# A change to a kernel

A Trainium2 kernel in Tile for eight cores. Each change is traced through the code before it is run; then its result is given, and at the end why.

## The reference

~~~python
import numpy as np
import jax
import jax.numpy as jnp
def _softmax(x, axis=-1):
    return jax.nn.softmax(x, axis=axis)
def _gelu(x):
    return jax.nn.gelu(x, approximate=True)
def _silu(x):
    return jax.nn.silu(x)
def _sigmoid(x):
    return jax.nn.sigmoid(x)
def _layernorm(x, axis=-1, eps=1e-05):
    m = jnp.mean(x, axis=axis, keepdims=True)
    v = jnp.var(x, axis=axis, keepdims=True)
    return (x - m) / jnp.sqrt(v + eps)
def _scatter_add(tgt, idx, src, axis=0):
    return tgt.at[idx].add(src)
def _segment_sum(src, seg, n):
    return jax.ops.segment_sum(src, seg, n)
kernel_name = 'mk_adaln_d1_jaxref_r4_0a29e5'
def setup_float32(seed: int=0):
    np.random.seed(seed)
    _w = jnp.asarray
    def _L0_attn_setup():
        import jax, jax.numpy as jnp
        import numpy as np
        B, C, L = (64, 128, 1024)
        key = jax.random.key(0)
        x = jax.random.normal(key, (B, C, L), dtype=jnp.float32)
        return {'x': x}
    _L0_attn_in = _L0_attn_setup()
    def _L0_ffn_setup():
        import jax, jax.numpy as jnp
        import numpy as np
        D_MODEL = 1024
        D_FF = 2752
        key = jax.random.key(0)
        k1, k2, k3, k4 = jax.random.split(key, 4)
        x = jax.random.normal(k1, (2, 512, D_MODEL), dtype=jnp.float32)
        W_gate = jax.random.normal(k2, (D_FF, D_MODEL), dtype=jnp.float32) * D_MODEL ** (-0.5)
        W_up = jax.random.normal(k3, (D_FF, D_MODEL), dtype=jnp.float32) * D_MODEL ** (-0.5)
        W_down = jax.random.normal(k4, (D_MODEL, D_FF), dtype=jnp.float32) * D_FF ** (-0.5)
        return {'x': x, 'W_gate': W_gate, 'W_up': W_up, 'W_down': W_down}
    _L0_ffn_in = _L0_ffn_setup()
    _L0_c = _w((lambda *s: np.random.randn(*s).astype(np.float32) * 0.05)(2, 1024))
    _L0_wmod = _w((lambda *s: np.random.randn(*s).astype(np.float32) * 0.05)(1024, 6 * 1024) * 1024 ** (-0.5))
    _d = {'L0_attn_x': _L0_attn_in['x'], 'L0_ffn_W_gate': _L0_ffn_in['W_gate'], 'L0_ffn_W_up': _L0_ffn_in['W_up'], 'L0_ffn_W_down': _L0_ffn_in['W_down'], 'L0_c': _L0_c, 'L0_wmod': _L0_wmod}
    _x0 = _d['L0_attn_x']
    _d['L0_attn_x'] = jax.random.normal(jax.random.fold_in(jax.random.key(0), 1), (2, 2048, 1024), dtype=_x0.dtype)
    del _x0
    return _d
def reference_float32(L0_attn_x, L0_ffn_W_gate, L0_ffn_W_up, L0_ffn_W_down, L0_c, L0_wmod):
    def _L0_attn_ref(x):
        import jax, jax.numpy as jnp
        import numpy as np
        B, C, L = (64, 128, 1024)
        b, c, l = x.shape
        q = jnp.transpose(x, (2, 0, 1))
        scale = jnp.asarray(c, x.dtype) ** 0.5
        scores = jnp.einsum('lnc,lmc->lnm', q, q) / scale
        prob = jax.nn.softmax(scores, axis=-1)
        msg = jnp.einsum('lnm,lmc->lnc', prob, q)
        return x + jnp.transpose(msg, (1, 2, 0))
    def _L0_ffn_ref(x, W_gate, W_up, W_down):
        import jax, jax.numpy as jnp
        import numpy as np
        D_MODEL = 1024
        D_FF = 2752
        out_shape = x.shape[:-1] + (W_down.shape[0],)
        xf = x.reshape(-1, x.shape[-1])
        up = jnp.einsum('td,fd->tf', xf, W_up)
        gate = jax.nn.silu(jnp.einsum('td,fd->tf', xf, W_gate))
        h = gate * up
        y = jnp.einsum('tf,df->td', h, W_down)
        return y.reshape(out_shape)
    x = L0_attn_x
    mod = (_silu(L0_c) @ L0_wmod).reshape(L0_c.shape[0], 6, 1, -1)
    sa, ca, ga, sb, cb, gb = (mod[:, 0], mod[:, 1], mod[:, 2], mod[:, 3], mod[:, 4], mod[:, 5])
    ga = (2 * (ga >= 0) - 1) * jnp.maximum(jnp.abs(ga), 0.25)
    gb = (2 * (gb >= 0) - 1) * jnp.maximum(jnp.abs(gb), 0.25)
    h = _layernorm(x, axis=-1) * (1 + ca) + sa
    x = x + ga * _L0_attn_ref(h)
    h = _layernorm(x, axis=-1) * (1 + cb) + sb
    x = x + gb * _L0_ffn_ref(h, L0_ffn_W_gate, L0_ffn_W_up, L0_ffn_W_down)
    return x
_drawn_inputs = setup_float32
def setup_float32(seed=0):
    import zlib
    import numpy as np
    out = dict(_drawn_inputs(seed))
    spreads = {}
    factors = {}
    for name, (base, spread) in spreads.items():
        noise = np.random.default_rng([zlib.crc32(name.encode()), seed]).standard_normal(out[name].shape)
        drawn = base * np.exp(spread * noise) if base else spread * noise
        out[name] = jnp.asarray(drawn.astype(out[name].dtype))
    for name, factor in factors.items():
        out[name] = (out[name] * factor).astype(out[name].dtype)
    return out
def setup_inputs():
    return {k: jnp.asarray(v).astype(jnp.bfloat16) for k, v in setup_float32(0).items()}
def reference(**inputs):
    out = reference_float32(**{k: v.astype(jnp.float32) for k, v in inputs.items()})
    return jax.tree.map(lambda v: v.astype(jnp.bfloat16), out)
~~~

## The kernel

This version passes the check below. Lines that stand in the diff are not repeated here, as marked.

~~~python
import numpy as np
import concourse.bass as bass
import concourse.tile as tile
from concourse import mybir
from concourse.masks import make_identity
ALL = ("core_a", "core_b", "hbm")
BF = mybir.dt.bfloat16
F32 = mybir.dt.float32
ACTF = mybir.ActivationFunctionType
ALU = mybir.AluOpType
GROUPS = [list(range(8))]
NB = 8
NJ = 21
LEFT = 64
CHUNKS = [[0, 1, 2, 3, 4], [5, 6, 7, 8, 9], [10, 11, 12, 13, 14], [15, 16, 17, 18, 19, 20, 21]]
WDCH = [list(range(0, 11)), list(range(11, 22))]
def input_shard_spec():
    return {
        "L0_attn_x": (None, ALL, None),
# ... lines 20 to 26 stand in the diff
    x_d = ins["L0_attn_x"]
    wg_d = ins["L0_ffn_W_gate"]
    wu_d = ins["L0_ffn_W_up"]
    wd_d = ins["L0_ffn_W_down"]
# ... lines 31 to 38 stand in the diff
    with big as big, per as per, wrk as wrk, tc.tile_pool(name="drp", bufs=1, space=bass.MemoryType.DRAM) as drp:
        A0 = 0
# ... lines 41 to 118 stand in the diff
            qaa = tl(big, [128, 2, 1024], BF, "qaa", offset=C0)
            qab = tl(big, [128, 2, 1024], BF, "qab", offset=C0 + 4096)
            qbb = tl(big, [128, 2, 1024], BF, "qbb", offset=C0 + 8192)
# ... lines 122 to 151 stand in the diff
                for j in CHUNKS[i]:
                    for w_sb in (wg_sb, wu_sb):
                        if j < NJ:
                            blocks.append((off, 128, w_sb[:, j * 128:(j + 1) * 128], ident[:]))
                            off += 128
                        else:
                            blocks.append((off, LEFT, w_sb[0:LEFT, NJ * 128:NJ * 128 + 128], ident[0:LEFT, 0:LEFT]))
# ... lines 159 to 165 stand in the diff
                    e = grp[-1][0] + grp[-1][1]
                    evac(stage[i][:, o0:e], pt[:, 0:e - o0])
            def transpose_wd(i):
# ... lines 169 to 175 stand in the diff
                            nc.tensor.transpose(pt[:, k, :], src, ident[:])
                        else:
                            nc.tensor.transpose(pt[0:LEFT, k, :], wd_sb[:, NJ * 128:2752], ident[:])
                    full = [j for j in grp if j < NJ]
                    evac(stage_d[i][:, g:g + len(full), :], pt[:, 0:len(full), :])
                    if len(full) < len(grp):
# ... lines 182 to 191 stand in the diff
                with tc.collective(replica_groups=GROUPS, shared_outs=[wgu[i][:] for i in idx], sems=len(idx), stream="w") as cc:
                    incs = []
                    for s, i in zip(cc.sems, idx):
# ... lines 195 to 275 stand in the diff
            T1 = tl(per, [128, 3, 8], F32, "T1")
            nc.vector.tensor_tensor(S3[:], Q[:, 0:3, :], K1[:], op=ALU.mult)
            nc.vector.tensor_tensor(S3[:], S3[:], K4[:], op=ALU.add)
            for q, K in ((3, K2), (4, K3)):
                nc.vector.tensor_tensor(T1[:], K[:], Q[:, q:q + 1, :].to_broadcast([128, 3, 8]), op=ALU.mult)
                nc.vector.tensor_tensor(S3[:], S3[:], T1[:], op=ALU.add)
            M = tl(per, [128, 2, 8], F32, "M")
            E = tl(per, [128, 2, 2, 8], F32, "E")
            nc.vector.tensor_tensor(M[:], S3[:, 0:2, :], S3[:, 1:3, :], op=ALU.max)
            nc.vector.tensor_tensor(E[:, 0], S3[:, 0:2, :], M[:], op=ALU.subtract)
            nc.vector.tensor_tensor(E[:, 1], S3[:, 1:3, :], M[:], op=ALU.subtract)
            nc.scalar.activation(E[:], E[:], ACTF.Exp, scale=float(2048.0 ** -0.5))
            nc.vector.tensor_tensor(M[:], E[:, 0], E[:, 1], op=ALU.add)
            nc.vector.reciprocal(M[:], M[:])
            nc.vector.tensor_tensor(M[:], M[:], g1[:], op=ALU.mult)
            kap = tl(per, [128, 2, 8], F32, "kap")
# ... lines 292 to 315 stand in the diff
                nc.vector.tensor_tensor(w[:], x1T[:, blk, :], mean[:], op=ALU.subtract)
# ... lines 317 to 325 stand in the diff
                for i, ch in enumerate(CHUNKS):
                    if j in ch:
                        return wgu[i], (j - ch[0]) * 256
            j = 0
            first = 3
            groups = [list(range(first))] + [[j] for j in range(first, NJ)]
            for grp in groups:
                pg = {}
                for j in grp:
                    pg[j] = (tl(ps, [128, 512], F32, "pg", tag="mm", bufs=6), tl(ps, [128, 512], F32, "pu", tag="mm", bufs=6))
                for r in range(NB):
                    for j in grp:
                        wt, o = wcol(j)
                        nc.tensor.matmul(pg[j][0][:], wt[:, r, o:o + 128], h2[:, r, :], start=(r == 0), stop=(r == 7))
                        nc.tensor.matmul(pg[j][1][:], wt[:, r, o + 128:o + 256], h2[:, r, :], start=(r == 0), stop=(r == 7))
                for j in grp:
                    sg = tl(wrk, [128, 512], BF, "sg", tag="t512", bufs=5)
                    nc.scalar.activation(sg[:], pg[j][0][:], ACTF.Silu)
                    nc.vector.tensor_tensor(actv[:, j, :], pg[j][1][:], sg[:], op=ALU.mult)
            wt, o = wcol(21)
            pl = tl(ps, [128, 512], F32, "pl", tag="mm", bufs=6)
            for r in range(NB):
                nc.tensor.matmul(pl[:], wt[:, r, o:o + 128], h2[:, r, :], start=(r == 0), stop=(r == 7))
            sg = tl(wrk, [128, 512], BF, "sg", tag="t512", bufs=5)
            up = tl(wrk, [64, 512], BF, "up", tag="up", bufs=1)
            nc.scalar.activation(sg[0:64, :], pl[0:64, :], ACTF.Silu)
            nc.scalar.copy(up[:], pl[64:128, :])
            nc.vector.tensor_tensor(actv[0:64, 21, :], up[:], sg[0:64, :], op=ALU.mult)
            wd = [tl(big, [128, 8, 11, 128], BF, f"wd{i}", offset=A0 + 22528 * i) for i in range(2)]
            with tc.collective(replica_groups=GROUPS, shared_outs=[wd[0][:], wd[1][:]], sems=2, stream="w") as cc:
                incs = []
                for i in range(2):
                    incs.append(cc.remote_dma_broadcast_einops(
                        wd[i][:].rearrange("p r a b -> p r (a b)"), stage_d[i][:].rearrange("p a b -> p (a b)"),
                        remote_sem=cc.sems[i], repeat="R p f -> S p R f"))
                for i in range(2):
                    cc.wait_inc(cc.sems[i], incs[i], acquire=[wd[i][:]])
            x1k = tl(big, [128, 4, 1024], BF, "x1k", offset=D0)
            for t in range(4):
                pt = tl(ps, [128, 1024], BF, "ptx", tag="tr", bufs=2)
# ... lines 366 to 376 stand in the diff
            nc.vector.tensor_copy(g2r[:], pgt[:])
            gbd = drp.tile([2, 1024], F32, name="gbd")
            nc.sync.dma_start(gbd[:].rearrange("b (k p) -> (b k) p", p=128), g2r[:])
            for b in range(2):
                nc.sync.dma_start(gb[:, b, :], gbd[b:b + 1, :].to_broadcast([128, 1024]))
            for t in range(4):
                b = t // 2
                ob = tl(wrk, [128, 1024], BF, "ob", tag="ob", bufs=2)
                for h in range(2):
                    po = tl(ps, [128, 512], F32, "po", tag="mm", bufs=6)
                    for j in range(22):
                        kk = 128 if j < NJ else LEFT
                        nc.tensor.matmul(po[:], actv[0:kk, j, t * 128:(t + 1) * 128],
                                         wd[j // 11][0:kk, 4 * h:4 * h + 4, j % 11, :], start=(j == 0), stop=(j == 21))
                    tmp = tl(wrk, [128, 512], BF, "tmp", tag="t512", bufs=5)
                    nc.vector.tensor_tensor(tmp[:], po[:], gb[:, b, 512 * h:512 * (h + 1)], op=ALU.mult)
                    nc.vector.tensor_tensor(ob[:, 512 * h:512 * (h + 1)], tmp[:], x1k[:, t, 512 * h:512 * (h + 1)], op=ALU.add)
                rec = tl(big, [128, 8, 1024], BF, f"rec{t}", offset=B0 + 16384 * (t % 2))
                with tc.collective(replica_groups=GROUPS, shared_outs=[rec[:]], sems=1, stream="o") as cc:
                    inc = cc.remote_dma_broadcast_einops(rec[:], ob[:], remote_sem=cc.sems[0], repeat="R p f -> S p R f")
                    cc.wait_inc(cc.sems[0], inc, acquire=[rec[:]])
                nc.sync.dma_start(
                    out[b].rearrange("(r t p) d -> t p r d", r=8, t=2)[t % 2], rec[:])
~~~

## The check

Each version is built for the chip and then run in the instruction-level simulator with its race detector on. The run must end, and the outputs must be finite and agree with the reference within bounds. A version can fail by a data race, a semaphore race, a deadlock, NaN or inf, wrong values, a read of memory that it has not written, or a refusal by the build. The simulator fills memory that was never written with NaN and refuses most reads of bytes that still belong to an earlier tile. Tile gives a tile its slot at its first write; tiles of one tag take their slots in the order in which the code first writes them, while other ready work may be reordered; a deadlock over slots is found when the kernel is built.

## Change 1, to the kernel above

~~~diff
--- before.py
+++ after.py
@@ -20,7 +20,6 @@
         "L0_ffn_W_gate": (None, ALL),
         "L0_ffn_W_up": (None, ALL),
         "L0_ffn_W_down": (ALL, None),
-        "L0_wmod": (None, ALL),
     }
 def kernel(tc, ins, outs):
     nc = tc.nc
@@ -31,8 +30,8 @@
     c_d = ins["L0_c"]
     wm_d = ins["L0_wmod"]
     out = outs[0]
-    sel_d = nc.inline_tensor(np.tile(np.eye(5, dtype=np.float32), (8, 1)), name="sel_tab")
-    id16_d = nc.inline_tensor(np.kron(np.eye(8), np.tile(np.eye(2), (2, 1))).astype(np.float32), name="id16_tab")
+    sel_d = nc.inline_tensor(np.tile(np.eye(4, dtype=np.float32), (8, 1)), name="sel_tab")
+    hl_d = nc.inline_tensor(np.kron(np.eye(8), np.tile(np.eye(2), (2, 1))).astype(np.float32), name="hl_tab")
     big = tc.tile_pool(name="big", bufs=1)
     per = tc.tile_pool(name="per", bufs=1)
     wrk = tc.tile_pool(name="wrk", bufs=3)
@@ -41,78 +40,92 @@
         B0 = 45056
         C0 = B0 + 47104
         D0 = C0 + 22528
+        E0 = D0 + 11264
         def tl(pool, shape, dt, name, **k):
             return pool.tile(shape, dt, name=name, **k)
         ch_cols = [sum(256 if j < NJ else 128 for j in ch) for ch in CHUNKS]
         ch_off = [A0, A0 + 20480, B0, B0 + 20480]
+        nc.scalar.preload_act_table_set("natural_log_exp_and_others")
         c_sb = tl(per, [16, 128], BF, "c_sb")
         nc.scalar.dma_start(c_sb[:], c_d[:, :].rearrange("b (k p) -> (b k) p", p=128))
+        sel = tl(per, [32, 4], F32, "sel")
+        hl = tl(per, [32, 16], F32, "hl")
+        nc.scalar.dma_start(sel[:], sel_d[:, :])
+        nc.scalar.dma_start(hl[:], hl_d[:, :])
+        pid = nc.sync.partition_id()
         xs = tl(big, [128, 4, 1024], BF, "xs", offset=B0)
-        for b in range(2):
-            for t in range(2):
-                nc.sync.dma_start(xs[:, b * 2 + t, :], x_d[b, t * 128:(t + 1) * 128, :])
-        wm = tl(big, [128, 8, 768], BF, "wm", offset=B0 + 8192)
-        for h in range(2):
-            nc.scalar.dma_start(
-                wm[:, 4 * h:4 * h + 4, :],
-                wm_d[512 * h:512 * (h + 1), :].rearrange("(k p) c -> p k c", p=128))
-        sel = tl(per, [40, 5], F32, "sel")
-        id16 = tl(per, [32, 16], F32, "id16")
-        nc.scalar.dma_start(sel[:], sel_d[:, :])
-        nc.scalar.dma_start(id16[:], id16_d[:, :])
-        ident = tl(per, [128, 128], BF, "ident")
-        make_identity(nc, ident[:])
-        oh = tl(per, [128, 5, 5], BF, "oh")
-        nc.vector.memset(oh[:], 0.0)
-        for q in range(5):
-            nc.vector.memset(oh[:, q, q:q + 1], 1.0)
-        ones = tl(per, [128, 128], BF, "ones")
-        nc.vector.memset(ones[:], 1.0 / 1024.0)
+        xorder = [0, 2, 1, 3]
+        for i in xorder:
+            nc.sync.dma_start(xs[:, i, :], x_d[i // 2, (i % 2) * 128:(i % 2 + 1) * 128, :])
+        wm = [tl(big, [128, 8, 384], BF, f"wm{h}", offset=B0 + 8192 + 6144 * h) for h in range(2)]
+        def load_wm(h):
+            for u in range(2):
+                nc.sync.dma_start(
+                    wm[h][:, 4 * u:4 * u + 4, :],
+                    wm_d[512 * u:512 * (u + 1), bass.ds(pid * 384 + 3072 * h, 384)].rearrange("(k p) c -> p k c", p=128))
         wg_sb = tl(big, [128, NJ * 128 + 128], BF, "wg_sb", offset=D0)
         wu_sb = tl(big, [128, NJ * 128 + 128], BF, "wu_sb", offset=D0 + 5632)
         wd_sb = tl(per, [128, 2752], BF, "wd_sb")
+        def load_gu(j0, j1):
+            for w_sb, w_d in ((wg_sb, wg_d), (wu_sb, wu_d)):
+                v = w_d[0:NJ * 128, :].rearrange("(p j) d -> p j d", j=NJ)
+                nc.sync.dma_start(w_sb[:, j0 * 128:j1 * 128].rearrange("p (j d) -> p j d", d=128), v[:, j0:j1, :])
+        load_wm(0)
+        load_gu(0, 5)
+        load_wm(1)
+        load_gu(5, NJ)
         for w_sb, w_d in ((wg_sb, wg_d), (wu_sb, wu_d)):
-            nc.sync.dma_start(
-                w_sb[:, 0:NJ * 128],
-                w_d[0:NJ * 128, :].rearrange("(p j) d -> p (j d)", j=NJ))
             nc.sync.dma_start(w_sb[0:LEFT, NJ * 128:NJ * 128 + 128], w_d[NJ * 128:2752, :])
         nc.sync.dma_start(wd_sb[:], wd_d[:, :])
+        ident = tl(per, [128, 128], BF, "ident")
+        make_identity(nc, ident[:])
+        oh = tl(per, [128, 32], BF, "oh")
+        nc.vector.memset(oh[:], 0.0)
+        nc.vector.memset(oh[:, 0:1], 1.0)
+        ones = tl(per, [128, 128], BF, "ones")
+        nc.vector.memset(ones[:], 1.0 / 1024.0)
+        epst = tl(per, [128, 1], F32, "epst")
+        nc.vector.memset(epst[:], 1e-5)
+        stage = [tl(per, [128, ch_cols[i]], BF, f"stage{i}") for i in range(4)]
+        stage_d = [tl(per, [128, 11, 128], BF, f"stage_d{i}") for i in range(2)]
         psA = tc.tile_pool(name="psA", bufs=1, space=bass.MemoryType.PSUM)
         with psA as ps:
-            th = tl(per, [16, 128], F32, "th")
-            nc.scalar.activation(th[:], c_sb[:], ACTF.Exp, scale=-1.0)
+            def trt(shape, dt, name):
+                return tl(ps, shape, dt, name, tag="tr", bufs=2)
+            def rowt(name):
+                return tl(ps, [128, 512], F32, name, tag="row", bufs=2)
+            ps_c = trt([128, 16], BF, "ps_c")
+            nc.tensor.transpose(ps_c[:], c_sb[:], ident[0:16, 0:16])
+            cT = tl(per, [128, 16], F32, "cT")
+            th = tl(per, [128, 16], F32, "th")
+            scT = tl(per, [128, 2, 16], BF, "scT")
+            nc.vector.tensor_copy(cT[:], ps_c[:])
+            nc.scalar.activation(th[:], cT[:], ACTF.Exp, scale=-1.0)
             nc.vector.tensor_scalar(th[:], th[:], 1.0, None, op0=ALU.add)
             nc.vector.reciprocal(th[:], th[:])
-            nc.vector.tensor_tensor(th[:], th[:], c_sb[:], op=ALU.mult)
-            sc = tl(per, [16, 2, 128], BF, "sc")
-            nc.vector.tensor_copy(sc[:, 0, :], th[:])
-            nc.vector.tensor_tensor(sc[:, 1, :], th[:], sc[:, 0, :], op=ALU.subtract)
-            ps_sc = tl(ps, [128, 2, 16], BF, "ps_sc", tag="tr", bufs=2)
-            for u in range(2):
-                nc.tensor.transpose(ps_sc[:, u, :], sc[:, u, :], ident[0:16, 0:16])
-            scT = tl(per, [128, 4, 8], BF, "scT")
-            nc.vector.tensor_copy(scT[:].rearrange("p b k -> p (b k)"), ps_sc[:].rearrange("p b k -> p (b k)"))
-            ps_mod = tl(ps, [4, 1024], F32, "ps_mod", tag="row", bufs=1)
-            for k in range(8):
-                nc.tensor.matmul(ps_mod[:, 0:512], scT[:, :, k], wm[:, k, 0:512], start=(k == 0), stop=(k == 7))
-                nc.tensor.matmul(ps_mod[:, 512:768], scT[:, :, k], wm[:, k, 512:768], start=(k == 0), stop=(k == 7))
-            modrow = tl(per, [4, 768], F32, "modrow")
-            nc.scalar.copy(modrow[:], ps_mod[:, 0:768])
-            modG = tl(per, [32, 768], F32, "modG")
-            with tc.collective(replica_groups=GROUPS, shared_outs=[modG[:]], sems=1, stream="mod") as cc:
-                inc = cc.remote_dma_broadcast_einops(modG[:], modrow[:], remote_sem=cc.sems[0], repeat="R b f -> S (R b) f")
-                cc.wait_inc(cc.sems[0], inc, acquire=[modG[:]])
+            nc.vector.tensor_tensor(th[:], th[:], cT[:], op=ALU.mult)
+            nc.vector.tensor_copy(scT[:, 0, :], th[:])
+            nc.vector.tensor_tensor(scT[:, 1, :], th[:], scT[:, 0, :], op=ALU.subtract)
+            scv = scT[:].rearrange("p u (b k) -> p (u b) k", k=8)
             z = tl(big, [128, 4, 1024], BF, "z", offset=B0 + 20480)
-            epst = tl(per, [128, 1], F32, "epst")
-            nc.vector.memset(epst[:], 1e-5)
             mv = tl(per, [128, 4, 2], F32, "mv")
             rs = tl(per, [128, 4], F32, "rs")
-            for i in range(4):
-                st = tl(wrk, [128, 2, 6], F32, "st", tag="st")
-                for h in range(2):
-                    nc.vector.bn_stats(st[:, h, :], xs[:, i, 512 * h:512 * (h + 1)])
-                nc.vector.bn_aggr(mv[:, i, :], st[:].rearrange("p a b -> p (a b)"))
-                nc.scalar.activation(rs[:, i:i + 1], mv[:, i, 1:2], ACTF.Ln, bias=epst[:])
+            junk = tl(big, [128, 1024], BF, "junk", offset=C0 + 20480)
+            nm = tl(per, [128, 2], F32, "nm")
+            for n, i in enumerate(xorder):
+                if n == 2:
+                    nc.scalar.activation(junk[:], xs[:, i, :], ACTF.Copy, accum_out=nm[:, 0:1])
+                    nc.vector.tensor_scalar(mv[:, i, 0:1], nm[:, 0:1], 1.0 / 1024.0, None, op0=ALU.mult)
+                    nc.vector.tensor_scalar(nm[:, 1:2], nm[:, 0:1], -1.0 / 1024.0, None, op0=ALU.mult)
+                    nc.scalar.activation(junk[:], xs[:, i, :], ACTF.Square, bias=nm[:, 1:2], accum_out=mv[:, i, 1:2])
+                    sc = 1.0 / 1024.0
+                else:
+                    st = tl(wrk, [128, 2, 6], F32, "st", tag="st")
+                    for h in range(2):
+                        nc.vector.bn_stats(st[:, h, :], xs[:, i, 512 * h:512 * (h + 1)])
+                    nc.vector.bn_aggr(mv[:, i, :], st[:].rearrange("p a b -> p (a b)"))
+                    sc = 1.0
+                nc.scalar.activation(rs[:, i:i + 1], mv[:, i, 1:2], ACTF.Ln, bias=epst[:], scale=sc)
                 nc.scalar.activation(rs[:, i:i + 1], rs[:, i:i + 1], ACTF.Exp, scale=-0.5)
                 nc.vector.tensor_scalar(z[:, i, :], xs[:, i, :], mv[:, i, 0:1], rs[:, i:i + 1],
                                         op0=ALU.subtract, op1=ALU.mult)
@@ -122,30 +135,123 @@
             for t in range(2):
                 nc.scalar.activation(qaa[:, t, :], z[:, t, :], ACTF.Square)
                 nc.vector.tensor_tensor(qab[:, t, :], z[:, t, :], z[:, 2 + t, :], op=ALU.mult)
-                nc.scalar.activation(qbb[:, t, :], z[:, 2 + t, :], ACTF.Square)
-            ps_st = tl(ps, [5, 1024], F32, "ps_st", tag="row", bufs=1)
-            for h in range(2):
-                n = 0
-                for t in range(2):
-                    for q, src in ((3, z[:, t, :]), (0, qaa[:, t, :]), (4, z[:, 2 + t, :]), (1, qab[:, t, :]), (2, qbb[:, t, :])):
-                        nc.tensor.matmul(ps_st[:, 512 * h:512 * (h + 1)], oh[:, q, :], src[:, 512 * h:512 * (h + 1)],
-                                         start=(n == 0), stop=(n == 9))
-                        n += 1
-            strow = tl(per, [5, 1024], F32, "strow")
-            nc.scalar.copy(strow[:], ps_st[:])
-            stG = tl(per, [40, 1024], F32, "stG")
+                if t == 0:
+                    nc.scalar.activation(qbb[:, t, :], z[:, 2 + t, :], ACTF.Square)
+                else:
+                    nc.vector.tensor_tensor(qbb[:, t, :], z[:, 2 + t, :], z[:, 2 + t, :], op=ALU.mult)
+            SA, CA, GA = range(3)
+            def mod_rows(h):
+                pm = rowt(f"pm{h}")
+                for k in range(8):
+                    nc.tensor.matmul(pm[0:4, 0:384], scv[:, :, k], wm[h][:, k, :], start=(k == 0), stop=(k == 7))
+                row = tl(per, [4, 384], F32, f"modrow{h}")
+                nc.scalar.copy(row[:], pm[0:4, 0:384])
+                G = tl(per, [32, 384], F32, f"modG{h}")
+                with tc.collective(replica_groups=GROUPS, shared_outs=[G[:]], sems=1, stream=f"mod{h}") as cc:
+                    inc = cc.remote_dma_broadcast_einops(G[:], row[:], remote_sem=cc.sems[0], repeat="R b f -> S (R b) f")
+                    cc.wait_inc(cc.sems[0], inc, acquire=[G[:]])
+                return G
+            def mod_cols(h, G):
+                pc = trt([128, 3, 16], F32, f"pc{h}")
+                for j in range(3):
+                    nc.tensor.matmul(pc[:, j, :], G[:, j * 128:(j + 1) * 128], hl[:], start=True, stop=True)
+                m = tl(per, [128, 2, 3, 8], F32, f"mod{h}")
+                for b in range(2):
+                    nc.vector.tensor_copy(
+                        m[:, b].rearrange("p c k -> p (c k)").rearrange("p (r j) -> p r j", j=3),
+                        pc[:].rearrange("p j (r b) -> p b r j", b=2)[:, b])
+                return m
+            G0 = mod_rows(0)
+            sp = [rowt("sp0"), rowt("sp1"), trt([128, 512], F32, "sp2")]
+            for t in range(2):
+                for g, src in ((3, z[:, t, :]), (4, z[:, 2 + t, :]), (1, qab[:, t, :]), (0, qaa[:, t, :]), (2, qbb[:, t, :])):
+                    for h in range(2):
+                        dst = sp[h][32 * g:32 * g + 32, :] if g < 4 else sp[2][32 * h:32 * h + 32, :]
+                        nc.tensor.matmul(dst, oh[:], src[:, 512 * h:512 * (h + 1)], start=(t == 0), stop=(t == 1),
+                                         tile_position=(0, 32 * (g if g < 4 else h)))
+            strow = tl(big, [128, 1536], F32, "strow", offset=B0 + 36864)
+            nc.gpsimd.memset(strow[64:128, 1024:1536], 0.0)
+            nc.scalar.copy(strow[:, 0:512], sp[0][:])
+            nc.vector.tensor_copy(strow[:, 512:1024], sp[1][:])
+            nc.scalar.copy(strow[0:64, 1024:1536], sp[2][0:64, :])
+            stG = tl(big, [32, 1536], F32, "stG", offset=E0)
             with tc.collective(replica_groups=GROUPS, shared_outs=[stG[:]], sems=1, stream="stat") as cc:
-                inc = cc.remote_dma_broadcast_einops(stG[:], strow[:], remote_sem=cc.sems[0], repeat="R q f -> S (R q) f")
+                inc = cc.remote_dma_broadcast_einops(stG[:], strow[0:128:32, :], remote_sem=cc.sems[0], repeat="R q f -> S (R q) f")
                 cc.wait_inc(cc.sems[0], inc, acquire=[stG[:]])
-            stage = [tl(per, [128, ch_cols[i]], BF, f"stage{i}") for i in range(4)]
-            stage_d = [tl(per, [128, 11, 128], BF, f"stage_d{i}") for i in range(2)]
+            mod = mod_cols(0, G0)
+            def clamp(dst, src, shape):
+                m = tl(wrk, shape, F32, "cl_m", tag="cl_m")
+                s = tl(wrk, shape, F32, "cl_s", tag="cl_s")
+                nc.vector.scalar_tensor_tensor(m[:], src, -1.0, src, op0=ALU.mult, op1=ALU.max)
+                nc.vector.tensor_scalar(m[:], m[:], 0.25, None, op0=ALU.max)
+                nc.vector.tensor_scalar(s[:], src, 0.0, 2.0, op0=ALU.is_ge, op1=ALU.mult)
+                nc.vector.scalar_tensor_tensor(dst, s[:], -1.0, m[:], op0=ALU.add, op1=ALU.mult)
+            A1 = tl(per, [128, 2, 8], F32, "A1")
+            nc.vector.tensor_scalar(A1[:], mod[:, :, CA, :], 1.0, None, op0=ALU.add)
+            hT = tl(big, [128, NB, 512], BF, "hT", offset=B0 + 28672)
+            Dt = tl(big, [128, NB, 256], BF, "Dt", offset=C0 + 12288)
+            for blk in range(0, NB, 2):
+                pt = trt([128, 2, 512], BF, "ptz")
+                for u in range(2):
+                    for i in range(4):
+                        nc.tensor.transpose(pt[:, u, i * 128:(i + 1) * 128], z[:, i, (blk + u) * 128:(blk + u + 1) * 128], ident[:])
+                for u in range(2):
+                    k = blk + u
+                    nc.scalar.activation(hT[:, k, 0:256], pt[:, u, 0:256], ACTF.Identity,
+                                         bias=mod[:, 0, SA, k:k + 1], scale=A1[:, 0, k:k + 1])
+                    nc.vector.tensor_scalar(hT[:, k, 256:512], pt[:, u, 256:512], A1[:, 1, k:k + 1], mod[:, 1, SA, k:k + 1],
+                                            op0=ALU.mult, op1=ALU.add)
+                    nc.gpsimd.tensor_tensor(Dt[:, k, :], hT[:, k, 256:512], hT[:, k, 0:256], op=ALU.subtract)
+            g1 = tl(per, [128, 2, 8], F32, "g1")
+            clamp(g1[:], mod[:, :, GA, :], [128, 2, 8])
+            gg = tl(per, [128, 2, 8], F32, "gg")
+            nc.vector.tensor_scalar(gg[:], g1[:], 2.0, None, op0=ALU.mult)
+            dg = tl(big, [128, 2, NB, 128], BF, "dg", offset=B0 + 43008)
+            for k in range(NB):
+                for b in range(2):
+                    nc.vector.tensor_scalar(dg[:, b, k, :], ident[:], gg[:, b, k:k + 1], None, op0=ALU.mult)
+            K1 = tl(per, [128, 3, 8], F32, "K1")
+            K2 = tl(per, [128, 3, 8], F32, "K2")
+            K3 = tl(per, [128, 3, 8], F32, "K3")
+            K4 = tl(per, [128, 3, 8], F32, "K4")
+            Aa, Ab, sa_, sb_ = A1[:, 0, :], A1[:, 1, :], mod[:, 0, SA, :], mod[:, 1, SA, :]
+            nc.gpsimd.memset(K2[:, 2, :], 0.0)
+            nc.gpsimd.memset(K3[:, 0, :], 0.0)
+            V = nc.vector
+            V.tensor_tensor(K1[:, 0, :], Aa, Aa, op=ALU.mult)
+            V.tensor_tensor(K1[:, 1, :], Aa, Ab, op=ALU.mult)
+            V.tensor_tensor(K1[:, 2, :], Ab, Ab, op=ALU.mult)
+            V.scalar_tensor_tensor(K2[:, 0, :], Aa, 2.0, sa_, op0=ALU.mult, op1=ALU.mult)
+            V.tensor_tensor(K2[:, 1, :], Aa, sb_, op=ALU.mult)
+            V.tensor_tensor(K3[:, 1, :], Ab, sa_, op=ALU.mult)
+            V.scalar_tensor_tensor(K3[:, 2, :], Ab, 2.0, sb_, op0=ALU.mult, op1=ALU.mult)
+            V.scalar_tensor_tensor(K4[:, 0, :], sa_, 2048.0, sa_, op0=ALU.mult, op1=ALU.mult)
+            V.scalar_tensor_tensor(K4[:, 1, :], sa_, 2048.0, sb_, op0=ALU.mult, op1=ALU.mult)
+            V.scalar_tensor_tensor(K4[:, 2, :], sb_, 2048.0, sb_, op0=ALU.mult, op1=ALU.mult)
+            NP = 4
+            base = tl(big, [128, NB - NP, 512], BF, "base", offset=C0 + 16384)
+            xb = []
+            def base_block(k, last):
+                p = tl(ps, [128, 512], F32, f"xb{k}", tag="xb", bufs=NP)
+                for i in range(4):
+                    nc.tensor.matmul(p[:, i * 128:(i + 1) * 128], xs[:, i, k * 128:(k + 1) * 128], ident[:], start=(i == 0), stop=False,
+                                     skip_group_check=True)
+                for b in range(2):
+                    nc.tensor.matmul(p[:, 256 * b:256 * (b + 1)], dg[:, b, k, :], hT[:, k, 256 * b:256 * (b + 1)], start=False, stop=last,
+                                     skip_group_check=True)
+                return p
+            for k in range(NP, NB):
+                p = base_block(k, True)
+                nc.scalar.copy(base[:, k - NP, :], p[:])
+            for k in range(NP):
+                xb.append(base_block(k, False))
             nev = [0]
             def evac(dst, src):
                 nev[0] += 1
                 if nev[0] % 2:
+                    nc.scalar.copy(dst, src)
+                else:
                     nc.vector.tensor_copy(dst, src)
-                else:
-                    nc.scalar.copy(dst, src)
             def transpose_chunk(i):
                 blocks = []
                 off = 0
@@ -159,7 +265,7 @@
                             off += LEFT
                 while blocks:
                     grp, blocks = blocks[:7], blocks[7:]
-                    pt = tl(ps, [128, 1024], BF, "pt", tag="tr", bufs=2)
+                    pt = trt([128, 1024], BF, "ptw")
                     o0 = grp[0][0]
                     for (o, n, src, idn) in grp:
                         nc.tensor.transpose(pt[:, o - o0:o - o0 + n], src, idn)
@@ -169,7 +275,7 @@
                 js = WDCH[i]
                 for g in range(0, 11, 6):
                     grp = js[g:g + 6]
-                    pt = tl(ps, [128, 8, 128], BF, "pt", tag="tr", bufs=2)
+                    pt = trt([128, 8, 128], BF, "ptd")
                     for k, j in enumerate(grp):
                         if j < NJ:
                             src = wd_sb[:, 0:NJ * 128].rearrange("p (q j) -> p j q", j=NJ)[:, j, :]
@@ -182,10 +288,6 @@
                         nc.vector.memset(stage_d[i][:, g + len(full), :], 0.0)
                         nc.vector.tensor_copy(stage_d[i][0:LEFT, g + len(full), :], pt[0:LEFT, len(full), :])
             wgu = [None] * 4
-            for i in range(4):
-                transpose_chunk(i)
-            for i in range(2):
-                transpose_wd(i)
             def send_chunks(idx):
                 for i in idx:
                     wgu[i] = tl(big, [128, 8, ch_cols[i]], BF, f"wgu{i}", offset=ch_off[i])
@@ -195,81 +297,15 @@
                         incs.append(cc.remote_dma_broadcast_einops(wgu[i][:], stage[i][:], remote_sem=s, repeat="R p f -> S p R f"))
                     for s, i, inc in zip(cc.sems, idx, incs):
                         cc.wait_inc(s, inc, acquire=[wgu[i][:]])
+            transpose_chunk(0)
+            transpose_chunk(1)
             send_chunks([0, 1])
-            xT = tl(big, [128, NB, 512], BF, "xT", offset=B0 + 28672)
-            zT = tl(big, [128, NB, 512], BF, "zT", offset=B0 + 36864)
-            for (dst, src) in ((xT, xs), (zT, z)):
-                for blk in range(0, NB, 2):
-                    pt = tl(ps, [128, 2, 512], BF, "pt2", tag="tr", bufs=2)
-                    for u in range(2):
-                        for i in range(4):
-                            nc.tensor.transpose(pt[:, u, i * 128:(i + 1) * 128], src[:, i, (blk + u) * 128:(blk + u + 1) * 128], ident[:])
-                    evac(dst[:, blk:blk + 2, :], pt[:])
-            ps_mc = tl(ps, [128, 6, 16], F32, "ps_mc", tag="col", bufs=1)
-            for j in range(6):
-                nc.tensor.matmul(ps_mc[:, j, :], modG[:, j * 128:(j + 1) * 128], id16[:], start=True, stop=True)
-            mod = tl(per, [128, 2, 6, 8], F32, "mod")
-            for b in range(2):
-                nc.vector.tensor_copy(
-                    mod[:, b].rearrange("p c k -> p (c k)").rearrange("p (r j) -> p r j", j=6),
-                    ps_mc[:].rearrange("p j (r b) -> p b r j", b=2)[:, b])
-            SA, CA, GA, SB, CB, GB = range(6)
-            def clamp(dst, src, shape):
-                m = tl(wrk, shape, F32, "cl_m", tag="cl_m")
-                s = tl(wrk, shape, F32, "cl_s", tag="cl_s")
-                nc.vector.scalar_tensor_tensor(m[:], src, -1.0, src, op0=ALU.mult, op1=ALU.max)
-                nc.vector.tensor_scalar(m[:], m[:], 0.25, None, op0=ALU.max)
-                nc.vector.tensor_scalar(s[:], src, 0.0, 2.0, op0=ALU.is_ge, op1=ALU.mult)
-                nc.vector.scalar_tensor_tensor(dst, s[:], -1.0, m[:], op0=ALU.add, op1=ALU.mult)
-            A1 = tl(per, [128, 2, 8], F32, "A1")
-            nc.vector.tensor_scalar(A1[:], mod[:, :, CA, :], 1.0, None, op0=ALU.add)
-            A2 = tl(per, [128, 2, 8], F32, "A2")
-            nc.vector.tensor_scalar(A2[:], mod[:, :, CB, :], 1.0, None, op0=ALU.add)
-            g1 = tl(per, [128, 2, 8], F32, "g1")
-            clamp(g1[:], mod[:, :, GA, :], [128, 2, 8])
-            S1 = mod[:, :, SA, :]
-            al = tl(per, [128, 2, 8], F32, "al")
-            ga2 = tl(per, [128, 2, 8], F32, "ga2")
-            nc.vector.scalar_tensor_tensor(al[:], g1[:], 2.0, A1[:], op0=ALU.mult, op1=ALU.mult)
-            nc.vector.scalar_tensor_tensor(ga2[:], g1[:], 2.0, S1, op0=ALU.mult, op1=ALU.mult)
-            nA = tl(per, [128, 8], F32, "nA")
-            nc.vector.tensor_scalar(nA[:], A1[:, 0, :], -1.0, None, op0=ALU.mult)
-            ds = tl(per, [128, 8], F32, "ds")
-            nc.vector.tensor_tensor(ds[:], mod[:, 1, SA, :], mod[:, 0, SA, :], op=ALU.subtract)
-            K1 = tl(per, [128, 3, 8], F32, "K1")
-            K2 = tl(per, [128, 3, 8], F32, "K2")
-            K3 = tl(per, [128, 3, 8], F32, "K3")
-            K4 = tl(per, [128, 3, 8], F32, "K4")
-            Aa, Ab, sa_, sb_ = A1[:, 0, :], A1[:, 1, :], mod[:, 0, SA, :], mod[:, 1, SA, :]
-            V = nc.gpsimd
-            V.memset(K2[:, 2, :], 0.0)
-            V.memset(K3[:, 0, :], 0.0)
-            V.tensor_tensor(K1[:, 0, :], Aa, Aa, op=ALU.mult)
-            V.tensor_tensor(K1[:, 1, :], Aa, Ab, op=ALU.mult)
-            V.tensor_tensor(K1[:, 2, :], Ab, Ab, op=ALU.mult)
-            nc.vector.scalar_tensor_tensor(K2[:, 0, :], Aa, 2.0, sa_, op0=ALU.mult, op1=ALU.mult)
-            V.tensor_tensor(K2[:, 1, :], Aa, sb_, op=ALU.mult)
-            V.tensor_tensor(K3[:, 1, :], Ab, sa_, op=ALU.mult)
-            nc.vector.scalar_tensor_tensor(K3[:, 2, :], Ab, 2.0, sb_, op0=ALU.mult, op1=ALU.mult)
-            nc.vector.scalar_tensor_tensor(K4[:, 0, :], sa_, 2048.0, sa_, op0=ALU.mult, op1=ALU.mult)
-            nc.vector.scalar_tensor_tensor(K4[:, 1, :], sa_, 2048.0, sb_, op0=ALU.mult, op1=ALU.mult)
-            nc.vector.scalar_tensor_tensor(K4[:, 2, :], sb_, 2048.0, sb_, op0=ALU.mult, op1=ALU.mult)
-            base = tl(big, [128, NB, 512], BF, "base", offset=C0 + 12288)
-            Dt = tl(big, [128, NB, 256], BF, "Dt", offset=B0)
+            G1 = mod_rows(1)
+            ps_q = trt([128, 5, 8], F32, "ps_q")
             for blk in range(NB):
-                u = tl(wrk, [128, 512], BF, "u", tag="t512", bufs=5)
-                for b in range(2):
-                    nc.scalar.activation(u[:, 256 * b:256 * (b + 1)], zT[:, blk, 256 * b:256 * (b + 1)], ACTF.Identity,
-                                         bias=ga2[:, b, blk:blk + 1], scale=al[:, b, blk:blk + 1])
-                nc.vector.tensor_tensor(base[:, blk, :], u[:], xT[:, blk, :], op=ALU.add)
-                v = tl(wrk, [128, 256], BF, "v", tag="v")
-                nc.vector.tensor_scalar(v[:], zT[:, blk, 256:512], A1[:, 1, blk:blk + 1], ds[:, blk:blk + 1],
-                                        op0=ALU.mult, op1=ALU.add)
-                nc.vector.scalar_tensor_tensor(Dt[:, blk, :], zT[:, blk, 0:256], nA[:, blk:blk + 1], v[:],
-                                               op0=ALU.mult, op1=ALU.add)
-            ps_q = tl(ps, [128, 5, 8], F32, "ps_q", tag="col", bufs=1)
-            for blk in range(NB):
-                nc.tensor.matmul(ps_q[:, :, blk], stG[:, blk * 128:(blk + 1) * 128], sel[:], start=True, stop=True)
+                nc.tensor.matmul(ps_q[:, 0:4, blk], stG[:, blk * 128:(blk + 1) * 128], sel[:], start=True, stop=True)
+            for u in range(4):
+                nc.tensor.matmul(ps_q[:, 4, u:8:4], stG[:, 1024 + u * 128:1024 + (u + 1) * 128], sel[:, 0:2], start=True, stop=True)
             Q = tl(per, [128, 5, 8], F32, "Q")
             nc.vector.tensor_copy(Q[:], ps_q[:])
             S3 = tl(per, [128, 3, 8], F32, "S3")
@@ -292,24 +328,41 @@
             nc.vector.tensor_tensor(kap[:, 0, :], E[:, 1, 0, :], M[:, 0, :], op=ALU.mult)
             nc.vector.scalar_tensor_tensor(kap[:, 1, :], E[:, 0, 1, :], -1.0, M[:, 1, :], op0=ALU.mult, op1=ALU.mult)
             x1T = tl(per, [128, NB, 512], BF, "x1T")
-            ps_m = tl(ps, [128, 512], F32, "ps_m", tag="lnm", bufs=1)
-            ps_v = tl(ps, [128, 512], F32, "ps_v", tag="lnv", bufs=1)
-            for blk in range(NB):
-                for b in range(2):
-                    nc.vector.scalar_tensor_tensor(x1T[:, blk, 256 * b:256 * (b + 1)], Dt[:, blk, :], kap[:, b, blk:blk + 1],
-                                                   base[:, blk, 256 * b:256 * (b + 1)], op0=ALU.mult, op1=ALU.add)
+            ps_m = rowt("ps_m")
+            ps_v = rowt("ps_v")
+            dk = tl(big, [128, 2, NP, 128], BF, "dk", offset=C0)
+            for n, k in enumerate([0, 4, 1, 5, 2, 6, 3, 7]):
                 sq = tl(wrk, [128, 512], BF, "sq", tag="sq", bufs=2)
-                nc.scalar.activation(sq[:], x1T[:, blk, :], ACTF.Square)
-                nc.tensor.matmul(ps_m[:], ones[:], x1T[:, blk, :], start=(blk == 0), stop=(blk == NB - 1))
-                nc.tensor.matmul(ps_v[:], ones[:], sq[:], start=(blk == 0), stop=(blk == NB - 1))
-            mean = tl(per, [128, 512], BF, "mean")
-            msq = tl(per, [128, 512], F32, "msq")
-            rst = tl(per, [128, 512], BF, "rst")
+                if k < NP:
+                    for b in range(2):
+                        if b == 0:
+                            nc.vector.tensor_scalar(dk[:, b, k, :], ident[:], kap[:, b, k:k + 1], None, op0=ALU.mult)
+                        else:
+                            nc.scalar.mul(dk[:, b, k, :], ident[:], kap[:, b, k:k + 1])
+                        nc.tensor.matmul(xb[k][:, 256 * b:256 * (b + 1)], dk[:, b, k, :], Dt[:, k, :], start=False, stop=True,
+                                         skip_group_check=True)
+                    nc.scalar.copy(x1T[:, k, :], xb[k][:])
+                    nc.vector.tensor_tensor(sq[:], x1T[:, k, :], x1T[:, k, :], op=ALU.mult)
+                else:
+                    for b in range(2):
+                        nc.vector.scalar_tensor_tensor(x1T[:, k, 256 * b:256 * (b + 1)], Dt[:, k, :], kap[:, b, k:k + 1],
+                                                       base[:, k - NP, 256 * b:256 * (b + 1)], op0=ALU.mult, op1=ALU.add)
+                    nc.scalar.activation(sq[:], x1T[:, k, :], ACTF.Square)
+                nc.tensor.matmul(ps_m[:], ones[:], x1T[:, k, :], start=(n == 0), stop=(n == NB - 1))
+                nc.tensor.matmul(ps_v[:], ones[:], sq[:], start=(n == 0), stop=(n == NB - 1))
+            mean = tl(big, [128, 512], BF, "mean", offset=C0 + 4096)
+            msq = tl(big, [128, 512], F32, "msq", offset=C0 + 2048)
+            rst = tl(big, [128, 512], BF, "rst", offset=C0 + 5120)
             nc.scalar.activation(msq[:], ps_m[:], ACTF.Square)
-            nc.scalar.copy(mean[:], ps_m[:])
+            nc.vector.tensor_copy(mean[:], ps_m[:])
             nc.vector.tensor_tensor(msq[:], ps_v[:], msq[:], op=ALU.subtract)
             nc.scalar.activation(msq[:], msq[:], ACTF.Ln, bias=epst[:])
             nc.scalar.activation(rst[:], msq[:], ACTF.Exp, scale=-0.5)
+            nc.scalar.preload_act_table_set("silu_and_others")
+            mod2 = mod_cols(1, G1)
+            SB, CB, GB = range(3)
+            A2 = tl(per, [128, 2, 8], F32, "A2")
+            nc.vector.tensor_scalar(A2[:], mod2[:, :, CB, :], 1.0, None, op0=ALU.add)
             h2 = tl(per, [128, NB, 512], BF, "h2")
             for blk in range(NB):
                 w = tl(wrk, [128, 512], BF, "w", tag="t512", bufs=5)
@@ -317,9 +370,13 @@
                 nc.vector.tensor_tensor(w[:], w[:], rst[:], op=ALU.mult)
                 for b in range(2):
                     nc.vector.tensor_scalar(h2[:, blk, 256 * b:256 * (b + 1)], w[:, 256 * b:256 * (b + 1)],
-                                            A2[:, b, blk:blk + 1], mod[:, b, SB, blk:blk + 1], op0=ALU.mult, op1=ALU.add)
+                                            A2[:, b, blk:blk + 1], mod2[:, b, SB, blk:blk + 1], op0=ALU.mult, op1=ALU.add)
+            for i in (2, 3):
+                transpose_chunk(i)
+            for i in range(2):
+                transpose_wd(i)
             send_chunks([2, 3])
-        psB = tc.tile_pool(name="psB", bufs=1, space=bass.MemoryType.PSUM)
+        psB = tc.tile_pool(name="psB", bufs=1, space=bass.MemoryType.PSUM, reuse_waits="tile")
         with psB as ps:
             actv = tl(big, [128, 22, 512], BF, "actv", offset=C0)
             def wcol(j):
@@ -366,11 +423,11 @@
                 for blk in range(NB):
                     nc.tensor.transpose(pt[:, blk * 128:(blk + 1) * 128], x1T[:, blk, t * 128:(t + 1) * 128], ident[:])
                 nc.vector.tensor_copy(x1k[:, t, :], pt[:])
-            gb = tl(per, [128, 2, 1024], F32, "gb")
+            gb = tl(big, [128, 2, 1024], F32, "gb", offset=E0)
             idf = tl(big, [128, 128], F32, "idf", offset=D0 + 8192)
             make_identity(nc, idf[:])
             g2 = tl(per, [128, 2, 8], F32, "g2")
-            clamp(g2[:], mod[:, :, GB, :], [128, 2, 8])
+            clamp(g2[:], mod2[:, :, GB, :], [128, 2, 8])
             pgt = tl(ps, [16, 128], F32, "pgt", tag="tr", bufs=2)
             nc.tensor.matmul(pgt[:], g2[:].rearrange("p b k -> p (b k)"), idf[:], start=True, stop=True)
             g2r = tl(per, [16, 128], F32, "g2r")
~~~

### Trace

1. Hunks in order.
 - Spec: `L0_wmod` leaves the shard dict.
 - Tables: `sel_tab` becomes tile(eye(4)), 32x4; `id16_tab` is renamed `hl_tab`.
 - Front: `E0`; table preload; `pid`; `xorder`; two `wm` halves at B0+8192 and B0+14336; weights loaded in pieces; `oh` now 128x32; PSUM helpers `trt` (tag tr, 2) and `rowt` (tag row, 2).
 - silu(c) is computed after the transpose; one layernorm tile moves to ScalarE through `accum_out` and `junk`.
 - Statistics: `sp0`, `sp1`, `sp2` with `tile_position`; `strow`, `stG` get new homes; modulation splits into `mod_rows` and `mod_cols`.
 - Attention: `hT`, `Dt`, `dg`, `base`, four `xb` banks, `dk`.
 - Tail: `mean`, `msq`, `rst` move to `big`; chunks 2, 3 and wd are transposed later; psB gets `reuse_waits="tile"`; `gb` moves to E0; `mod2` replaces `mod` for SB, CB, GB.

2. Does the unsharded `wm_d` still give each core its columns? `c_d[:, :]` is read whole as 16x128, and the spec's line numbering (attn_x on 19, wmod last) leaves no entry for `L0_c`, so an unlisted input arrives whole. The slice is `pid * 384 + 3072 * h`: pid 0 takes 0..383, pid 3 takes 1152..1535, pid 7 takes 2688..3071, and h=1 adds 3072. The six 1024-column parts divide as SA, CA, GA and SB, CB, GB. This rests on pid equalling the rank R in the group, which no printed line states; `GROUPS` as list(range(8)) makes it the natural reading.

3. Modulation indices. `scv` maps (u b) to row 2u+b, with strides 16 and 8 that merge to 8. `row` is [4,384]; G row is 4R+2u+b. `hl` maps row 4r+2u+b to column 2r+b, so high and low halves add. Column block 3R+j is c*8+k; `m[:, b]` viewed "(r j)" with j=3 has 24 entries, and the source view is [128,8,3]. Shapes agree.

4. Silu operands: `ps_c` is a bf16 transpose of a bf16 input with `ident[0:16, 0:16]`, and `cT` is written before `th` reads it. Exp, +1, reciprocal, times c gives silu. `scT` takes the rounded value and the residual. Every name has a writer.

5. Layernorm for n=2, i=1. Copy with `accum_out` gives the sum in `nm[:,0]`; mean and negative mean follow on VectorE; Square with bias −mean sums the squared deviations into `mv[:, 1, 1:2]`; Ln uses scale 1/1024 plus eps. The other tiles use scale 1 on the variance. `junk` spans C0+20480..22528, ending at D0, clear of everything printed. Tile's tracking orders the crossings between engines.

6. Statistics. For g=3, 4, 1, 0, 2 and each h, `dst` is quadrant g of `sp[h]`, or quadrant h of `sp2` for g=4. Can `start=(t == 0)` on one g wipe another open group in the bank? The Trainium skill's PSUM page says `first_mm` clears the bank on only the quadrants written, and that groups in different quadrants are independent. M=32 at start 32g covers exactly one quadrant, and `tile_position` (0, 32g) agrees with the output start. No wiping.

7. Are all copied bytes written? `sp0`, `sp1` get quadrants 0..3, all 32 rows each because `oh` has 32 columns (the rest zero). `sp2` rows 0..63 are written and only `sp[2][0:64, :]` is read. `strow[64:128, 1024:1536]` is memset. The send takes partitions 0, 32, 64, 96, stepping through dim 0. `stG` row is 4R+q. `sel` sums over R: quantity q<4 for each of 8 blocks. For quantity 4, `sel[:, 0:2]` gives columns h=0, 1 and writes `ps_q[:, 4, u:8:4]`, blocks u and u+4. u=0 gives 0, 4; u=3 gives 3, 7. All 40 columns are filled, each by a lone start/stop matmul.

8. Banks: tr 2 + row 2 + xb 4 = 8, one 2 KiB bank each ([128,1024] bf16 or [128,512] fp32). Slot cycles: row goes pm0, sp0, sp1, pm1, ps_m, ps_v; sp1 waits for pm0's copy, pm1 for sp0's or sp1's copy, whichever frees its slot first, ps_m and ps_v for the rest. tr goes ps_c, sp2, pc0, four ptz, the chunk tiles, ps_q, pc1, later chunks; every evacuation depends only on work earlier in code. xb: k=4..7 fill four slots, each freed by its copy into `base`; k=0..3 then hold them to the end with no further claimant. No cycle appears.

9. `base_block`: i=0 starts and clears the bank; i=1..3 with start False find clear bits and overwrite; dg for b=0 adds onto columns 0..255, b=1 onto 256..511. Could i=1 be issued before i=0? xs[0] is loaded first in `xorder`, and code order gives i=0 the earlier place. Later `dk` matmuls add with set bits, and nothing else starts in those banks meanwhile. The value is x + 2g·h + kap·D. With message h_a + p_ab(h_b − h_a) plus h, that is the reference; `kap[:,1]` carries the minus sign.

10. SBUF overlaps, in bytes from B0: xs 0..8192, wm to 20480, z to 28672, hT to 36864, strow to 43008, dg to 47104 = C0. From C0: qaa, qab, qbb to 12288, Dt to 16384, base to 20480, junk to 22528. `dk` 0..2048, `msq` to 4096, `mean` to 5120, `rst` to 6144 lie over the q tiles, long dead. wgu2 (20480) and wgu3 (26624) cover B0..C0, and their readers are earlier in code. stG (6144) and gb (8192) share E0 in turn; x1k and idf end at D0+8704, below E0.

11. Space: big ends at 134144; per loses base-era tiles, stG and gb, and holds roughly 48 KB; wrk about 12 KB. Near 195 KB against about 208 KiB: room.

12. Operand rules. GpSimd touches hT, Dt, strow, K2, K3, all SBUF. ScalarE and VectorE both read one `ptz` bank; Tile orders a same-bank pair on two engines. `nc.scalar.mul` with a [128,1] multiplier is new: ScalarE scale may be a per-partition pointer, so it is legal for the engine, though the builder's signature is not printed. Ln, Exp, Square, Copy, Identity match the preloaded set's fillers.

13. Weights: piece j 0..4 then 5..20 of view "(p j) d"; together 0..2687, then the 64 leftover rows. Chunk 0 needs only the first piece. The late transposes read wg_sb, wu_sb, wd_sb before x1k takes D0. stage tiles are filled before their send.

14. psB: mm 6 + tr 2 = 8 banks over psA's. `reuse_waits="tile"` must order each new bank after the old tile's last access; its implementation is not visible, and its name promises exactly that.

15. Weighing: no printed line yields a certain fault. The riskiest new access is the start-False accumulation in `xb`, held open across other PE work; it closes on `start=(i == 0)` once per bank and four private slots. Residual doubt lies in `reuse_waits`, pid against rank, and checks on `scalar.mul` and interleaved groups. The forecast is that it passes.

Verdict before the run: it passes the check (chance of passing: 82 in 100).

### Result

The version passed the check.

## Why change 1 passed

A near version gave wrong values:

~~~text
AssertionError: relative error 7.936955e-01 > 2e-2
assert 0.7936954634323619 < 0.02
~~~

From that version to this one:

~~~diff
--- before.py
+++ after.py
@@ -235,5 +235,5 @@
                 p = tl(ps, [128, 512], F32, f"xb{k}", tag="xb", bufs=NP)
                 for i in range(4):
-                    nc.tensor.matmul(p[:, i * 128:(i + 1) * 128], xs[:, i, k * 128:(k + 1) * 128], ident[:], start=True, stop=False,
+                    nc.tensor.matmul(p[:, i * 128:(i + 1) * 128], xs[:, i, k * 128:(k + 1) * 128], ident[:], start=(i == 0), stop=False,
                                      skip_group_check=True)
                 for b in range(2):
~~~

The easiest place to break is `base_block`: four transposing matmuls fill 128-column pieces of one `xb` bank, then two `dg` matmuls must add onto them. The deciding rule is on the Trainium skill's PSUM page. A `first_mm` matmul clears the has_written bits, not the data, of its whole 2 KiB bank on every quadrant it writes. A later matmul without it overwrites wherever the bit is clear.

Here M=128, so all four quadrants are affected. With `start=(i == 0)` the bank's bits are cleared once per block. Pieces 1 to 3 find clear bits, overwrite and set them; both `dg` matmuls then add, giving x plus 2g·h. For k below 4 the later `dk` matmuls add as well, still with `start=False`.

The near version differs only by `start=True` on all four. Each piece clears its predecessors' bits, so after i=3 only columns 384 to 511 are set. The `dg` matmul for b=0 replaces columns 0 to 255; the one for b=1 replaces 256 to 383 and adds to the rest. The residual x is lost for three of the four token tiles, in all eight blocks. That fits the message: finite values, relative error 7.936955e-01 against 2e-2, with no race reported.

On a chip. No chip run of this version is shown, and a pass in the simulator leaves that open.

The trace in hindsight. The forecast was right. Step 9 decided it, tracing cleared bits, overwrite and then add.

Step 5 is false in "clear of everything printed": `actv` at `C0` takes 22·512·2 = 22528 bytes, up to D0, so it covers `junk` at C0+20480. It is harmless, because `junk` is dead by then. Step 10's map leaves `actv` out too. Step 12 is false in "match the preloaded set's fillers": the ScalarE page gives exp and ln as what `natural_log_exp_and_others` is named for.

Step 9's "xs[0] is loaded first" gives issue order, not completion. Steps 2 (pid equal to rank) and 14 (`reuse_waits="tile"`) rested on guesses. The pass settles these in the simulator, along with `nc.scalar.mul` with a pointer multiplier.

To carry over. When several matmuls fill column pieces of one PSUM bank and later ones add onto them, check that just the first matmul issued there has `start=True`: each start clears the written-bits of the whole bank on the quadrants it writes, and later adds then overwrite.
